# A change to a kernel

A Trainium2 kernel in raw Bass. Each change is traced through the code before it is run; then its result is given, and at the end why.

## The inputs

From the reference program:

~~~python
kernel_name = 'mk_prb_d2_jaxref_r4_c7d531'
~~~

The reference program's inputs, by name, type and shape:

~~~text
L0_attn_hidden_states: float32 [4, 1024, 256]
L0_attn_alpha: float32 [1, 1, 256]
L0_attn_fc_w: float32 [256, 256]
L0_attn_fc_b: float32 [256]
L0_attn_fc_r_w: float32 [256, 256]
L0_attn_fc_r_b: float32 [256]
L0_attn_fc_i_w: float32 [256, 256]
L0_attn_fc_i_b: float32 [256]
L0_attn_fc_gate_w: float32 [256, 256]
L0_attn_fc_gate_b: float32 [256]
L0_attn_norm_w: float32 [256]
L0_attn_norm2_w: float32 [256]
L0_attn_mlp_gate_w: float32 [768, 256]
L0_attn_mlp_gate_b: float32 [768]
L0_attn_mlp_fc_w: float32 [768, 256]
L0_attn_mlp_fc_b: float32 [768]
L0_attn_out_w: float32 [256, 768]
L0_attn_out_b: float32 [256]
L0_ffn_fast_b: float32 [16, 16]
L0_ffn_w_fc: float32 [1024, 256]
L0_ffn_w_proj: float32 [256, 1024]
L0_ffn_u: float32 [1024, 16]
L0_ffn_v: float32 [16, 256]
L0_ffn_gate: float32 []
L1_attn_norm_w: float32 [256]
L1_attn_skip_w: float32 [512, 256]
L1_attn_in_w: float32 [512, 256]
L1_attn_conv_w: float32 [512, 4]
L1_attn_conv_b: float32 [512]
L1_attn_wd1: float32 [64, 512]
L1_attn_wd2: float32 [512, 64]
L1_attn_wd2_b: float32 [512]
L1_attn_wB: float32 [16, 512]
L1_attn_wC: float32 [16, 512]
L1_attn_A_log: float32 [512, 16]
L1_attn_W_D: float32 [512]
L1_attn_out_w: float32 [256, 512]
L1_ffn_gate_w: float32 [256, 8]
L1_ffn_gate_b: float32 [8]
L1_ffn_w1: float32 [8, 256, 2048]
L1_ffn_b1: float32 [8, 2048]
L1_ffn_w2: float32 [8, 1024, 256]
L1_ffn_b2: float32 [8, 256]
~~~

## The kernel

This version passes the check below. Parts that the changes do not touch are left out, as marked.

~~~python
import math
from contextlib import ExitStack
import concourse.bass as bass
from concourse import mybir
P = 128
F32 = mybir.dt.float32
F32R = mybir.dt.float32r
BF16 = mybir.dt.bfloat16
I32 = mybir.dt.int32
U32 = mybir.dt.uint32
ALU = mybir.AluOpType
ACT = mybir.ActivationFunctionType
# ... lines 13 to 15 left out
D = 256
KD = D // P
T = 512
NCH = NTOK // T
CPS = SEQ // T
SUB = T // P
MLP = 768
KM = MLP // P
HID = 1024
KH = HID // P
# ... lines 26 to 30 left out
V0 = {}
_at = 0
for _name, _n in (("r_b", KD), ("i_b", KD), ("hs_b", KD), ("gate_b", KD), ("mg_b", KM), ("mf_b", KM),
                  ("norm_w", KD), ("norm2_w", KD), ("alpha", KD)):
    V0[_name] = _at
    _at += _n
NV0 = _at
def identity(pool, tile, done):
    pool.memset(tile[:, :], 0.0).then_inc(done, 1)
    pool.wait_ge(done, 1)
    pool.affine_select(out=tile[:, :], in_=tile[:, :], compare_op=ALU.not_equal, fill=1.0, base=0,
                       pattern=[[-1, P]], channel_multiplier=1).then_inc(done, 1)
NE = 8
TOPK = 2
FF = 1024
KF = FF // P
NJ = NTOK // P
NPICK = TOPK * NJ
S = 256
NT = (NTOK * TOPK + NE * (S - 1)) // S
assert NT % 2 == 1
NSLOT = NT * S
# ... lines 53 to 59 stand in the diff
    for name, times in steps:
        first[name] = n
# ... lines 62 to 68 stand in the diff
LR = 6 * RANK
def layer0(nc, dram):
    for name, shape in (("rec", (NSLOT, REC)), ("ext", (P, NJ, EXT))):
        dram[name] = nc.dram_tensor("scratch_" + name, shape, F32, kind="Internal").ap()
    order = ([f"F{m}" for m in range(FMS)] + ["MS"] + [f"F{m}" for m in range(FMS, FRB)] + ["RB"]
             + [f"F{m}" for m in range(FRB, KH)])
    gates_at = len(order)
    for m in range(KM):
        order += [f"MG{m}", f"MF{m}"] + {MLATE: ["N0", "N1", "Q0", "Q1"], MLATE + 1: ["L"]}.get(m, [])
    order += [f"O{s}" for s in range(SUB)] + ["HT0", "HT1", "XT0", "XT1", "R0", "R1", "I0", "I1", "ZX", "H0", "H1", "GA0", "GA1"]
    late = ("N0", "N1", "Q0", "Q1", "L")
    uses, place = [0] * BANKS, {}
    for p, g in enumerate(order):
        b = (p if p < gates_at else p + 4) % BANKS
        place[g] = (b, uses[b])
        uses[b] += 1
    skips = [sum(1 for g in order[:order.index("HT0")] if place[g][0] == b) for b in range(BANKS)]
    for g in late:
        place[g] = (place[g][0], place[g][1] + uses[place[g][0]])
    with ExitStack() as ctx:
# ... lines 89 to 94 left out
        w_mh, w_ml = (sb(n, [P, KD, 2 * MLP], F32R) for n in ("w_mh", "w_ml"))
        w_t = sb("w_t", [P, KD, HID], F32R)
        w_o = sb("w_o", [P, KM, D])
        w_j = sb("w_j", [P, KH, D], F32R)
        scale_j = sb("scale_j", [P, 1, D])
        scale_col = sb("scale_col", [P, 2, KH])
# ... lines 101 to 103 left out
        vec = sb("vec", [P, NV0])
        brow = sb("brow", [P, D])
# ... lines 106 to 112 left out
        ident = sb("ident", [P, P])
# ... lines 114 to 124 left out
        x1, xres = both_x[:, 0], both_x[:, 1]
# ... lines 126 to 140 left out
        qT = sb("qT", [P, KD, T])
        oT = qT
        quad = sb("quad", [P, 4 * KD, T])
        hs2 = quad[:, 0:KD]
# ... lines 145 to 148 left out
        fTh, fTl = (sb(n, [P, KH, T], F32R) for n in ("fTh", "fTl"))
# ... lines 150 to 155 left out
        w_m = mT[:].rearrange("p (k a) t -> p k (a t)", k=KD)
        w_f = normed1[:].rearrange("p a s d -> p a (s d)")
        abs_j = both_x[:].rearrange("p a s d -> p (a s) d")
# ... lines 159 to 164 left out
        keep = sb("keep", [P, 1])
        filled = [sem(f"filled{i}") for i in range(BANKS)]
        drained = [sem(f"drained{i}") for i in range(BANKS)]
        small_in, wf_in, wp_in, wj_in, wm_in, wo_in = (sem("small_in"), sem("wf_in"), sem("wp_in"), sem("wj_in"), sem("wm_in"),
                                                       sem("wo_in"))
        x_in, vec_in = sem("x_in"), sem("vec_in")
        xres_in = sem("xres_in")
# ... lines 172 to 175 left out
        s_prepa, p_prep = sem("s_prepa"), sem("p_prep")
# ... lines 177 to 179 left out
        s_xTh, s_xb = sem("s_xTh"), sem("s_xb")
# ... lines 181 to 187 left out
        s_scan = sem("s_scan")
        s_carry = sem("s_carry")
        s_og = sem("s_og")
# ... lines 191 to 216 left out
        small_loads = [(low_v[:], dram["low_v"]), (low_b[:], dram["low_b"]),
                       *((low_u[k * RANK:(k + 1) * RANK], dram["low_u"]) for k in range(LR // RANK)),
                       (low_g[:], dram["low_g"].to_broadcast([P, 1]))]
        small_all = 16 * len(small_loads)
        late_loads = [(w_o[:], dram["w_o"]), (brow[:], dram["out_b"].to_broadcast([P, D])),
                      (gb[:], dram["gate_b"].to_broadcast([P, 8])), (gw[:], dram["gate_w"])]
# ... lines 223 to 226 left out
        def _(sp_):
            sp_.dma_start(xt[:], rows(dram["x"], 0)).then_inc(x_in, 16)
            sp_.dma_start(vec[:], dram["vec0"]).then_inc(vec_in, 16)
# ... lines 230 to 233 left out
            sp_.dma_start(abs_j, dram["w_j"]).then_inc(wj_in, 16)
            sp_.dma_start(w_m, dram["w_m"]).then_inc(wm_in, 16)
# ... lines 236 to 253 left out
            def chunk(c, more, head=False):
                wait_drained(sp_, f"O{SUB - 1}", c - 1)
                sp_.dma_start(xres, rows(dram["x"], c)).then_inc(xres_in, 16)
                if not head:
                    store(c - 1)
                if more:
                    wait_filled(sp_, "HT1", c)
                    sp_.dma_start(xt[:], rows(dram["x"], c + 2)).then_inc(x_in, 16)
            chunk(0, True, True)
            with sp_.Fori(0, NCH - 2) as c:
                chunk(c + 1, True)
            chunk(NCH - 1, False)
# ... lines 266 to 269 left out
            sp_.wait_ge(zero_out, 16 * (NT + 1))
            for s in (x1p_out, xn1_out, xrT_out):
                sp_.wait_ge(s, 16 * NCH + 16)
        @block.gpsimd
        def _(pool):
            identity(pool, ident, s_id)
            for tile, value in ((inv_d, 1.0 / D), (inv_h, 1.0 / HID), (neghalf, -0.5),
                                (carry, 0.0), (keep, 1.0), (eps_ln, EPS_LN)):
                pool.memset(tile[:], value).then_inc(s_const, 1)
            pool.memset(empty[:], 0.0).then_inc(s_zero, 1)
            pool.wait_ge(s_zero, 1)
            pool.iota(empty[:, :, D].bitcast(I32), pattern=[[P, S // P]], base=0, channel_multiplier=1).then_inc(s_zero, 1)
            pool.wait_ge(s_const, 6)
            def row_scales(sm, mvt, done, base, eps_rms):
                var = mvt[:, :, 1]
                pool.tensor_tensor(sm[:, 0], var, eps_ln[:], ALU.add).then_inc(done, 1)
                pool.tensor_scalar(sm[:, 1], var, 1.0 + eps_rms, eps_rms * EPS_LN, ALU.mult, ALU.add).then_inc(done, 1)
                pool.wait_ge(done, base + 2)
                pool.tensor_tensor(sm[:, 2:4], sm[:, 0:2], neghalf[:], ALU.pow).then_inc(done, 1)
# ... lines 289 to 305 stand in the diff
            act.wait_ge(vec_in, 16)
            al = vec[:, V0["alpha"]:V0["alpha"] + KD]
            act.activation(sp[:, 0], al, ACT.Abs).then_inc(s_prepa, 1)
            act.wait_ge(s_prepa, PREPA["abs"])
            act.activation(sp[:, 1], sp[:, 0], ACT.Exp, scale=-1.0).then_inc(s_prepa, 1)
            act.wait_ge(s_prepa, PREPA["exp"])
            act.activation(sp[:, 2], sp[:, 1], ACT.Ln, bias=1.0).then_inc(s_prepa, 1)
            act.wait_ge(wf_in, 16)
            for a in range(2):
                act.activation(abs_f[:, :, a], wf_parts[:, :, a], ACT.Abs).then_inc(s_prepa, 1)
            act.wait_ge(wp_in, 16)
            for a in range(2):
                for k in range(KD):
                    act.activation(w_ph[:, k, a * T:(a + 1) * T], w_p[:, k, a * T:(a + 1) * T], ACT.Copy,
                                   scale=vec[:, V0["norm_w"] + k:V0["norm_w"] + k + 1]).then_inc(s_prepa, 1)
            for a in range(2):
                act.activation(wf_parts[:, :, a], wf_parts[:, :, a], ACT.Sign).then_inc(s_prepa, 1)
            def turned_x(c):
                for k in range(KD):
                    wait_filled(act, f"XT{k}", c)
                    act.activation(xnTh[:, k], ps(f"XT{k}")[:], ACT.Copy).then_inc(s_xTh, 1)
            def gates(c, names):
                for name, dst, b, f in (("R", rT, "r_b", ACT.Sigmoid), ("I", iT, "i_b", ACT.Sigmoid),
# ... lines 329 to 335 left out
                    for k in range(KD):
                        wait_filled(act, f"{name}{k}", c)
                        inc_drained(act.activation(dst[:, k], ps(f"{name}{k}")[:], f,
                                                   bias=vec[:, V0[b] + k:V0[b] + k + 1]), f"{name}{k}")
            def turned_zx(c):
                wait_filled(act, "ZX", c)
                act.activation(zx[:], ps("ZX")[0:LR], ACT.Copy).then_inc(s_zx, 1)
            act.wait_ge(small_in, small_all)
            act.wait_ge(p_prep, PREPT["z"])
            for g in range(3):
                act.activation(z_hl[:, :, g, 0], bank[0][:, 0:KD * RANK].rearrange("p (k r) -> p k r", k=KD), ACT.Copy,
                               scale=low_g[:, 0:1]).then_inc(s_prepa, 1)
            turned_x(-1)
            act.wait_ge(wj_in, 16)
            act.activation(w_j[:], abs_j, ACT.Sign).then_inc(s_prepa, 1)
            act.wait_ge(s_prepa, PREPA["sign_j"])
            act.activation(abs_j, abs_j, ACT.Abs).then_inc(s_prepa, 1)
            act.wait_ge(s_prepd, PREPD["w_pl"] + 2 * KD - 1)
            gates(-1, ("R", "I"))
            def relu(ms, c, head):
                for m in ms:
                    wait_filled(act, f"F{m}", c)
                    if m == 2 and not head:
                        act.wait_ge(xn1_out, c * 16)
                    inc_drained(act.activation(relu_f[m], ps(f"F{m}")[:], ACT.Relu, scale=scale_col[:, 0, m:m + 1]), f"F{m}")
                    wait_drained(act, f"F{m}", c)
                    act.activation(relu_f[m], relu_f[m], ACT.Square).then_inc(s_fsq, 1)
            def high_f(ms, c):
                for m in ms:
                    act.wait_ge(s_fsq, c * KH + (m + 1))
                    act.activation(fTh[:, m], relu_f[m], ACT.Copy).then_inc(s_fh, 1)
            def decay(c):
                for k in range(KD):
                    wait_drained(act, f"R{k}", c)
                    if k == 0:
                        act.wait_ge(s_scan, (c + 1) * KD + KD)
                    act.activation(aT[:, k], rT[:, k], ACT.Exp, scale=ca[:, k:k + 1]).then_inc(s_a, 1)
            def root(c):
                for k in range(KD):
                    act.wait_ge(s_a2, c * KD + (KD + k + 1))
                    act.activation(qT[:, k], qT[:, k], ACT.Sqrt, bias=1.0, scale=-1.0).then_inc(s_q, 1)
            def turned_q(c):
                for k in range(KD):
                    wait_filled(act, f"Q{k}", c)
                    inc_drained(act.activation(xr1T[:, k], ps(f"Q{k}")[:], ACT.Copy), f"Q{k}")
            act.wait_ge(s_prepd, PREPD["ca"] + 2)
# ... lines 382 to 399 stand in the diff
                    if m >= 2:
                        wait_drained(act, f"MF{m - 2}", c)
                    inc_drained(act.activation(mg[:, m % 2], ps(g)[:], ACT.Gelu,
                                               bias=vec[:, V0["mg_b"] + m:V0["mg_b"] + m + 1]), g)
                    high_f(range(2 * m, min(2 * m + 2, KH)), c)
                    if m == MLATE and not head:
                        turned_q(c - 1)
                if more:
                    turned_x(c)
                    gates(c, ("R", "I"))
                    decay(c)
                    turned_zx(c)
                    root(c)
                    gates(c, ("GA",))
            chunk(0, True, True)
            with act.Fori(0, NCH - 2) as c:
                chunk(c + 1, True)
            chunk(NCH - 1, False)
            act.wait_ge(xrT_out, NCH * 16)
            turned_q(NCH - 1)
        @block.vector
        def _(dve):
# ... lines 422 to 442 left out
            dve.wait_ge(s_prepa, PREPA["ln"])
            al = vec[:, V0["alpha"]:V0["alpha"] + KD]
            dve.tensor_scalar(sp[:, 0], al, 0.0, None, ALU.max).then_inc(s_prepd, 1)
            dve.wait_ge(s_prepd, PREPD["ca"])
            dve.tensor_tensor(sp[:, 1], sp[:, 0], sp[:, 2], ALU.add).then_inc(s_prepd, 1)
            dve.wait_ge(s_prepd, PREPD["ca"] + 1)
            dve.tensor_scalar(ca[:], sp[:, 1], -8.0, None, ALU.mult).then_inc(s_prepd, 1)
            def low_wp(a):
                cols = slice(a * T, (a + 1) * T)
                for k in range(KD):
                    dve.wait_ge(s_prepa, PREPA["w_ph"] + a * KD + k)
                    dve.scalar_tensor_tensor(out=w_pl[:, k, cols], in0=w_p[:, k, cols],
                                             scalar=vec[:, V0["norm_w"] + k:V0["norm_w"] + k + 1], in1=f32(w_ph[:, k, cols]),
# ... lines 456 to 471 left out
            def candidate(c):
                for k in range(KD):
                    wait_filled(dve, f"H{k}", c)
                    wait_drained(dve, f"I{k}", c)
                    inc_drained(dve.scalar_tensor_tensor(
                        out=tT[:, k], in0=ps(f"H{k}")[:], scalar=vec[:, V0["hs_b"] + k:V0["hs_b"] + k + 1],
                        in1=iT[:, k], op0=ALU.add, op1=ALU.mult), f"H{k}")
# ... lines 479 to 482 left out
            def x_sums(c):
                for k in range(KD):
                    wait_drained(dve, f"XT{k}", c)
                    dve.tensor_tensor(hs2[:, k], f32(xnTh[:, k]), f32(xnTl[:, k]), ALU.add).then_inc(s_xsum, 1)
            dve.sem_inc(s_scan, KD)
            dve.sem_inc(s_carry, 3)
# ... lines 489 to 491 left out
            def masked(a):
                dve.wait_ge(s_prepd, PREPD["half_f"] + a)
                dve.tensor_tensor(abs_f[:, :, a], abs_f[:, :, a], half_f[:, a:a + 1].to_broadcast([P, KD, T]),
                                  ALU.is_gt).then_inc(s_prepd, 1)
            def ternary(a):
                dve.wait_ge(s_prepd, PREPD[f"mask_{a}"])
                dve.wait_ge(s_prepa, PREPA["sign_f"] + a)
# ... lines 499 to 505 left out
            for g in range(3):
                dve.wait_ge(s_prepa, PREPA["z_h"] + 2)
# ... lines 508 to 515 left out
            dve.tensor_scalar(scale_col[:, 0], bank[0][:, 0:KH], 2.0, None, ALU.mult).then_inc(s_prepd, 1)
            dve.wait_ge(s_prepd, PREPD["scale_col"])
            dve.reciprocal(scale_col[:, 1], scale_col[:, 0]).then_inc(s_prepd, 1)
            squares(-1)
            candidate(-1)
            low_zx(-1)
            dve.wait_ge(p_prep, PREPT["spread"])
            for a in range(2):
                half = slice(a * T, (a + 1) * T)
                dve.tensor_tensor(low_u[:, half], low_u[:, half], bank[1 + a][0:LR], ALU.mult).then_inc(s_prepd, 1)
            x_sums(-1)
            dve.wait_ge(s_const, 6)
            def low_u_rows():
                dve.wait_ge(s_prepa, PREPA["u_h"])
                dve.tensor_tensor(u_hl[4 * RANK:LR], low_u[4 * RANK:LR], f32(u_hl[4 * RANK:LR]), ALU.subtract).then_inc(s_prepd, 1)
            def ternary_j():
                dve.wait_ge(p_prep, PREPT["mean_j"])
                dve.tensor_scalar(scale_j[:, 0], ps("N0")[:, 0:D], 1e-5, None, ALU.max).then_inc(s_prepd, 1)
                dve.tensor_scalar(half_j[:, 0], ps("N0")[:, 0:D], 1e-5, 0.5, ALU.max, ALU.mult).then_inc(s_prepd, 1)
                dve.wait_ge(s_prepd, PREPD["scale_j"] + 1)
                dve.tensor_tensor(abs_j, abs_j, half_j.to_broadcast([P, KH, D]), ALU.is_gt).then_inc(s_prepd, 1)
                dve.wait_ge(s_prepd, PREPD["mask_j"])
# ... lines 538 to 544 stand in the diff
            def rows_out(c):
                dve.wait_ge(s_st1, c * 9 + 9)
                dve.wait_ge(s_pw1, c * 3 + 3)
                dve.wait_ge(xn1_out, c * 16 + 16)
                centre(x1, mv1, small1, s_l1, xn1, xr1)
            def sums_out(c):
                dve.wait_ge(s_l1, c * 12 + 8)
                for s in range(SUB):
                    dve.tensor_tensor(x1[:, s], x1[:, s], xn1[:, s], ALU.add).then_inc(s_l1, 1)
            def turned_n(c):
                for k in range(KD):
                    wait_filled(dve, f"N{k}", c)
                    inc_drained(dve.tensor_copy(xn1T[:, k], ps(f"N{k}")[:]), f"N{k}")
            def logits(c):
                wait_filled(dve, "L", c)
                inc_drained(dve.tensor_tensor(lg[:, bass.ds(c * SUB, SUB), :], ps("L")[:, 0:SUB * 8].rearrange("p (s e) -> p s e", e=8),
                                              gb[:].rearrange("p (o e) -> p o e", o=1).to_broadcast([P, SUB, 8]),
                                              ALU.add), "L")
            def chunk(c, more, head=False):
                for k in range(KD):
                    dve.wait_ge(s_q, c * KD + (k + 1))
                    wait_drained(dve, f"H{k}", c - 1)
                    dve.tensor_tensor(tT[:, k], tT[:, k], qT[:, k], ALU.mult).then_inc(s_s, 1)
                if head:
                    low_u_rows()
                for k in range(KD):
                    dve.wait_ge(s_s, c * KD + (k + 1))
                    dve.wait_ge(s_carry, c * 3 + 3)
                    dve.tensor_tensor_scan(oT[:, k], aT[:, k], tT[:, k], carry[:, k:k + 1],
                                           ALU.mult, ALU.add).then_inc(s_scan, 1)
# ... lines 575 to 583 stand in the diff
                    dve.wait_ge(s_og, c * KD + (k + 1))
                    dve.wait_ge(s_xsum, c * KD + (k + 1))
                    dve.tensor_tensor(hs2[:, k], oT[:, k], hs2[:, k], ALU.add).then_inc(s_hs2, 1)
# ... lines 587 to 601 stand in the diff
                        inc_drained(ins, "RB")
                        wait_drained(dve, "RB", c)
                    else:
                        ins.then_inc(s_h2, 1)
                        dve.wait_ge(s_h2, c + 1)
                    dve.tensor_tensor(h2l[:, k], sq[:, k], f32(h2h[:, k]), ALU.subtract).then_inc(s_h2l, 1)
                if more:
                    dve.wait_ge(x_in, c * 16 + 32)
                    statistics(xt, stats, mv, s_st, c * 9 + 9)
                for m in range(KM):
                    wait_filled(dve, f"MF{m}", c)
                    wait_drained(dve, f"MG{m}", c)
                    inc_drained(dve.scalar_tensor_tensor(
                        out=mT[:, m], in0=ps(f"MF{m}")[:], scalar=vec[:, V0["mf_b"] + m:V0["mf_b"] + m + 1],
                        in1=mg[:, m % 2], op0=ALU.add, op1=ALU.mult), f"MF{m}")
                    for j in range(2 * m, min(2 * m + 2, KH)):
                        dve.wait_ge(s_fh, c * KH + (j + 1))
                        dve.tensor_tensor(fTl[:, j], relu_f[j], f32(fTh[:, j]), ALU.subtract).then_inc(s_fl, 1)
                    if head and m == MLATE:
                        ternary_j()
                    if not head and m == MLATE - 2:
                        dve.wait_ge(s_fl, c * KH + KH // 2)
                        rows_out(c - 1)
                    if not head and m == MLATE - 1:
                        sums_out(c - 1)
                    if not head and m == MLATE:
                        turned_n(c - 1)
                    if not head and m == KM - 1:
                        logits(c - 1)
                if more:
                    dve.wait_ge(s_st, c * 9 + 18)
                    dve.wait_ge(s_pw, c * 3 + 6)
                    centre(xt, mv, small, s_ln, xn, hn, [0])
                dve.wait_ge(s_xb, c + 1)
                dve.wait_ge(x1p_out, c * 16 + 16)
                for s in range(SUB):
                    wait_filled(dve, f"O{s}", c)
                    if s >= 2:
                        dve.wait_ge(s_x1, c * SUB + (s - 1))
                    dve.tensor_tensor(tern_out[:, s % 2], ps(f"O{s}")[:, D:2 * D], scale_j[:, 0], ALU.mult).then_inc(s_to, 1)
                    inc_drained(dve.tensor_tensor(x1[:, s], ps(f"O{s}")[:, 0:D], xres[:, s], ALU.add), f"O{s}")
                    dve.wait_ge(s_to, c * SUB + (s + 1))
                    wait_drained(dve, f"O{s}", c)
                    dve.tensor_tensor(x1[:, s], x1[:, s], tern_out[:, s % 2], ALU.add).then_inc(s_x1, 1)
                    if more and s + 1 < SUB:
                        centre(xt, mv, small, s_ln, xn, hn, [s + 1])
                if more:
                    turned_h(c)
                dve.wait_ge(s_x1, c * SUB + SUB)
# ... lines 651 to 660 stand in the diff
            chunk(NCH - 1, False)
            rows_out(NCH - 1)
            sums_out(NCH - 1)
            turned_n(NCH - 1)
            logits(NCH - 1)
        @block.tensor
        def _(pe):
            mm = pe.matmul
            pe.wait_ge(s_const, 6)
            pe.wait_ge(s_id, 2)
            for a in range(2):
                pe.wait_ge(s_prepa, PREPA["abs_f"] + a)
                for k in range(KD):
                    last = mm(bank[1 + a][:], inv_d[:], abs_f[:, k, a], start=(k == 0), stop=(k == KD - 1))
                last.then_inc(p_prep, 1)
            pe.wait_ge(small_in, small_all)
            for k in range(KD):
                last = mm(bank[0][:, k * RANK:(k + 1) * RANK], low_v[:, k * P:(k + 1) * P], low_b[:], start=True, stop=True)
            last.then_inc(p_prep, 1)
# ... lines 680 to 694 left out
            def turn(g, src, k, c):
                wait_bank(pe, g, c)
                for s in range(SUB):
                    last = pe.transpose(ps(g)[:, s * P:(s + 1) * P], src[:, s, k * P:(k + 1) * P], ident[:])
                inc_filled(last, g)
            def mean_columns():
                wait_drained(pe, "R1", -1)
                pe.wait_ge(s_prepd, PREPD["half_f"] + 1)
                for m in range(KH):
                    at = m % (KH // 2) * P
                    last = mm(bank[0][:, m:m + 1], half_f[:, m // (KH // 2), at:at + P], ident[:, 0:1], start=True, stop=True)
                last.then_inc(p_prep, 1)
            def spread():
                pe.wait_ge(s_prepd, PREPD["scale_col"] + 1)
                for m in range(KH):
                    at = m % (KH // 2) * P
                    if m % (KH // 2) == 0:
                        wait_drained(pe, f"I{m // (KH // 2)}", -1)
                    last = mm(bank[1 + m // (KH // 2)][0:LR, at:at + P], scale_col[:, 1, m:m + 1].to_broadcast([P, LR]),
                              ident[:], start=True, stop=True)
# ... lines 715 to 759 left out
            def mean_j():
                wait_bank(pe, "N0", -1)
                pe.wait_ge(s_prepa, PREPA["abs_j"])
                for k in range(KH):
                    last = mm(ps("N0")[:, 0:D], inv_h[:], abs_j[:, k], start=(k == 0), stop=(k == KH - 1))
# ... lines 765 to 780 left out
            def chunk(c, more, head=False):
                def h2_ready(part, k):
                    pe.wait_ge((s_h2h, s_h2l)[part], c * KD + (k + 1))
                for m in range(KH):
                    if head and m == 0:
                        pe.wait_ge(s_prepd, PREPD["u_s"] + 1)
                    if m == FMS:
# ... lines 788 to 794 left out
                    if m == FRB:
                        wait_bank(pe, "RB", c)
                        pe.wait_ge(s_rinv, c + 1)
                        for s in range(SUB):
                            last = mm(ps("RB")[:, s * P:(s + 1) * P], rinv[:, s:s + 1].to_broadcast([P, P]), ident[:], start=True,
# ... lines 800 to 802 left out
                    if m in (0, KH // 2):
                        pe.wait_ge(s_prepd, PREPD[f"tern_{m // (KH // 2)}"])
# ... lines 805 to 815 left out
                for g, cols in pair:
                    wait_bank(pe, g, c)
                    for k in range(KD):
                        h2_ready(0, k)
                        mm(ps(g)[:], w_mh[:, k, cols], h2h[:, k], start=(k == 0), stop=False)
                        mm(ps(g)[:], w_ml[:, k, cols], h2h[:, k], start=False, stop=False)
                for g, cols in pair:
                    for k in range(KD):
                        h2_ready(1, k)
                        last = mm(ps(g)[:], w_mh[:, k, cols], h2l[:, k], start=False, stop=(k == KD - 1))
                    inc_filled(last, g)
                for m in range(1, KM):
                    for j, name in enumerate(("MG", "MF")):
                        if head and name + str(m) == 'MF5':
                            pe.wait_ge(s_prepd, PREPD["scale_j"] + 1)
                        product(f"{name}{m}", (w_mh, w_ml), slice(j * MLP + m * P, j * MLP + (m + 1) * P), (h2h, h2l), KD, c)
                    if m == MLATE and head:
                        mean_j()
                        skip(late[:4], -1)
                    elif m == MLATE:
                        turned_rows(c - 1)
                    if m == MLATE + 1 and head:
                        skip(late[4:], -1)
                    elif m == MLATE + 1:
                        router(c - 1)
                pe.wait_ge(s_hs2, c * KD + KD)
                pe.wait_ge(s_wj, 1)
                pe.wait_ge(wo_in, late_all)
                for s in range(SUB):
                    wait_bank(pe, f"O{s}", c)
# ... lines 846 to 852 stand in the diff
                        mm(tern, fTh[:, m, cols], w_j[:, m], start=False, stop=False, skip_group_check=True)
                        mm(tern, fTl[:, m, cols], w_j[:, m], start=False, stop=False, skip_group_check=True)
                    for m in range(KM):
                        if s == 0:
                            wait_drained(pe, f"MF{m}", c)
                        last = mm(out, mT[:, m, cols], w_o[:, m], start=False, stop=(m == KM - 1), skip_group_check=True)
                    inc_filled(last, f"O{s}")
                if more:
                    project(c)
                else:
                    skip(order[order.index("HT0"):], c)
            chunk(0, True, True)
            with pe.Fori(0, NCH - 2) as c:
                chunk(c + 1, True)
            chunk(NCH - 1, False)
            skip([g for g in order[:order.index("N0")]], NCH)
            turned_rows(NCH - 1)
            skip([g for g in order[order.index("Q1") + 1:order.index("L")]], NCH)
            router(NCH - 1)
E_IN = 512
KE = E_IN // P
NST = 16
DR = 64
# ... lines 876 to 885 left out
def mamba(nc, dram):
# ... lines 887 to 913 left out
    with ExitStack() as ctx:
# ... lines 915 to 933 left out
        vec = sb("vec", [P, NV1])
        A = sb("A", [P, KE * NST])
        ident = sb("ident", [P, P])
        sel = sb("sel", [3 * 2 * NST, NST], BF16)
        xr = sb("xr", [P, KD, T])
        xres = xr[:].rearrange("p k t -> p (k t)").rearrange("p (s d) -> p s d", d=D)
# ... lines 940 to 950 left out
        brow = drb[DR:DR + 2 * NST]
# ... lines 952 to 982 left out
        before, cmpt, texf, tex = part([P, NPICK, NE]), part([1, NT, NE]), part([1, NT]), part([1, NT], I32)
# ... lines 984 to 997 left out
        s_exp, s_bx, s_cb, s_scan, s_carry, s_hc, s_y = (sem("s_exp"), sem("s_bx"), sem("s_cb"), sem("s_scan"), sem("s_carry"),
# ... lines 999 to 1006 left out
        def conv_w(e, k):
            at = V1["conv_w"] + e * TAPS + k
            return vec[:, at:at + 1]
        def column(name, e):
            return vec[:, V1[name] + e:V1[name] + e + 1]
# ... lines 1012 to 1018 left out
        def _(sp):
            sp.dma_start(lg, dram["logits"]).then_inc(lg_in, 16)
            sp.dma_start(vec[:], dram["vec1"]).then_inc(vec_in, 16)
# ... lines 1022 to 1035 left out
            def load_res(p):
# ... lines 1037 to 1040 left out
                sp.dma_start(xres, dram["x1p"][p * T:(p + 1) * T, :].rearrange("(s p) d -> p s d", p=P)).then_inc(res_in, 16)
            def store_b(p):
                sp.wait_ge(s_row, p + 1)
                sp.dma_start(bT[p], brow[0:NST]).then_inc(b_out, 16)
            def load_b(G):
# ... lines 1046 to 1052 left out
                src = bT[p:p + 1, j * NG:(j + 1) * NG, :].to_broadcast([P, NG, T])
# ... lines 1054 to 1116 left out
        def _(pool):
            identity(pool, ident, s_id)
# ... lines 1119 to 1147 left out
            def extra(q, n):
# ... lines 1149 to 1153 left out
                if n == 16:
# ... lines 1155 to 1157 left out
                    pool.tensor_tensor(bcr, brow, bc3[p % 2][DR:DR + 2 * NST], ALU.subtract).then_inc(s_res, 1)
# ... lines 1159 to 1171 left out
                if n in (26, 30):
# ... lines 1173 to 1176 left out
                    pool.tensor_tensor(lw[:, cols], lw[:, cols], w[:, cols], ALU.add).then_inc(s_lw, 1)
                if n in (27, 31):
# ... lines 1179 to 1181 left out
                    pool.tensor_tensor(dl[p % 2][:, cols], lw[:, cols], dl[p % 2][:, cols], ALU.add).then_inc(s_dl, 1)
                if n == 28:
                    times_x(p, 0)
            def inputs(u):
# ... lines 1186 to 1195 left out
                pool.tensor_tensor(bx[:, u % NB], ux[:, cols], slot.to_broadcast([P, HALF, T]), ALU.mult).then_inc(s_bx, 1)
# ... lines 1197 to 1219 left out
        def _(act):
            act.wait_ge(vec_in, 16)
            act.activation(A[:], vec[:, V1["A_log"]:V1["A_log"] + KE * NST], ACT.Exp).then_inc(s_prep, 1)
            act.wait_ge(s_id, 2)
            for e in range(KE):
                for k in range(TAPS):
                    act.activation(taps[:, e * TAPS + k], ident[:], ACT.Copy, scale=conv_w(e, k)).then_inc(s_diag, 1)
            for e in range(KE):
                act.activation(diag[:, e], ident[:], ACT.Copy, scale=column("W_D", e)).then_inc(s_diag, 1)
            def take_in(p, e):
                wait_filled(act, f"IN{e}", p)
                act.activation(region(p, e), rb[:], ACT.Copy).then_inc(drained, 1)
# ... lines 1232 to 1236 left out
            def take_skip(p, s):
# ... lines 1238 to 1240 left out
                act.activation(sk[p % 2][:, s], rb[:], ACT.Copy).then_inc(drained, 1)
            def take_turn(p, e):
                wait_filled(act, f"T{e}", p)
                act.activation(y1[:, e], rb[:], ACT.Copy).then_inc(drained, 1)
# ... lines 1245 to 1250 left out
            def take_rows(p):
# ... lines 1252 to 1257 left out
                act.activation(brow, rb[DR:DR + 2 * NST], ACT.Copy).then_inc(s_row, 1)
                act.activation(bc3[p % 2][DR:DR + 2 * NST, :], rb[DR:DR + 2 * NST], ACT.Copy).then_inc(s_hi, 1)
                act.activation(dr, rb[0:DR], ACT.Copy).then_inc(drained, 1)
            def take_rest(p):
                act.wait_ge(s_res, p + 1)
                act.activation(bc2, bcr, ACT.Copy).then_inc(s_mid, 1)
                act.wait_ge(s_mid, 2 * p + 1)
                act.activation(bc3[p % 2][2 * NST:4 * NST, :], bc2, ACT.Copy).then_inc(s_mid, 1)
# ... lines 1266 to 1273 left out
            def take_out(p, j):
# ... lines 1275 to 1277 left out
                act.activation(mo[:], rb[:].rearrange("p (s d) -> p s d", s=2), ACT.Copy).then_inc(drained, 1)
            def extra(q, n):
# ... lines 1280 to 1297 left out
                if 0 <= p < NCH:
# ... lines 1299 to 1302 left out
                    if n in (20, 24):
# ... lines 1304 to 1306 left out
                        act.activation(both, both, ACT.Exp, scale=-1.0).then_inc(s_ez, 1)
# ... lines 1308 to 1320 left out
            def decay(u):
                q, n = u // NU, u % NU
                j = n // NST
                if n % NST == 0:
                    act.wait_ge(s_dl, 2 * q + j + 1)
                    act.wait_ge(s_A, 1)
                    if q % 2 == 1:
# ... lines 1328 to 1330 left out
                        act.activation(dec0[:, j], A[:, e * NST:(e + 1) * NST], ACT.Exp,
                                       scale=dl[q % 2][:, e, 0:1]).then_inc(s_dec, 1)
                if u >= NA:
                    act.wait_ge(s_scan, u - NA + 1)
                for i in range(HALF):
                    e = HALF * j + i
                    at = e * NST + n % NST
                    act.activation(da[u % NA][:, i, i:T], dl[q % 2][:, e, i:T], ACT.Exp, scale=A[:, at:at + 1]).then_inc(s_exp, 1)
            def resume(u):
                q, n = u // NU, u % NU
                j = n // NST
                if q % 2 == 1:
                    act.wait_ge(s_bx, u + 1)
                    act.wait_ge(s_carry, q // 2 * NU + n + 1)
                    act.wait_ge(s_dec, q // 2 * 2 + j + 1)
                    first_in = bx[:, u % NB, 1, 0:1]
                    act.activation(first_in, carry[:, n % NST, HALF * j + 1:HALF * j + 2], ACT.Identity, bias=first_in,
                                   scale=dec0[:, j, n % NST:n % NST + 1]).then_inc(s_fix, 1)
            def keep(u):
                q, n = u // NU, u % NU
                if q % 2 == 0:
# ... lines 1352 to 1355 left out
                    act.activation(carry[:, n % NST, HALF * j:HALF * (j + 1)], hh[:, u % 2, :, T - 1], ACT.Copy).then_inc(s_carry, 1)
# ... lines 1357 to 1366 left out
            for u in range(STEPS):
                if u + 2 < STEPS:
                    decay(u + 2)
                keep(u)
# ... lines 1371 to 1377 left out
            act.activation(mo2, da[0][:, 0].rearrange("p (s d) -> p s d", s=2), ACT.Copy).then_inc(drained, 1)
        @block.vector
        def _(dve):
# ... lines 1381 to 1386 left out
            def over(row, k):
                return row.rearrange("p (o n) -> p o n", o=1).to_broadcast([row.shape[0], k, row.shape[1]])
# ... lines 1389 to 1397 left out
            for k in range(KD):
                dve.tensor_scalar(w_si[:, k], w_si[:, k], vec[:, V1["norm_w"] + k:V1["norm_w"] + k + 1], None,
# ... lines 1400 to 1406 left out
            picks = pick.rearrange("p k (j o) -> p (k j) o", o=1).to_broadcast([P, NPICK, NE])
            step(dve.tensor_tensor(oh, picks, over(io_e, NPICK), ALU.is_equal))
            dve.wait_ge(s_ex, 1)
            step(dve.tensor_scalar(ex[:, 2], ex[:, 1], 1.0, None, ALU.add))
# ... lines 1411 to 1418 left out
            for e in range(NE):
                step(dve.tensor_tensor_scan(incl[:, e], onesrow, tot[:, e], 0.0, ALU.mult, ALU.add), False)
            dve.wait_ge(s_d, done[0])
            step(dve.tensor_tensor(cmp, over(io_m, NE), incl[:, :, NPICK - 1:NPICK].to_broadcast([P, NE, TMAX]), ALU.is_lt))
            step(dve.tensor_reduce(nt, cmp, AX_X, ALU.add))
            step(dve.tensor_tensor_scan(tend, ones[:, 0:NE], nt, 0.0, ALU.mult, ALU.add))
# ... lines 1425 to 1427 left out
            step(dve.tensor_tensor(before, ps_before.rearrange("p (a e) -> p a e", e=NE),
                                   incl.rearrange("p e a -> p a e"), ALU.add))
            step(dve.tensor_tensor(before, before, over(base, NPICK), ALU.add))
            step(dve.tensor_tensor(before, before, oh, ALU.mult))
            step(dve.tensor_reduce(dstf, before, AX_X, ALU.add))
            step(dve.tensor_copy(dst[:], dstf))
            step(dve.tensor_tensor(cmpt, io_t.rearrange("p (t o) -> p t o", o=1).to_broadcast([1, NT, NE]),
                                   over(tend[0:1, :], NT), ALU.is_ge))
            step(dve.tensor_reduce(texf, cmpt, AX_X, ALU.add))
# ... lines 1437 to 1439 left out
            for j in range(2):
# ... lines 1441 to 1445 left out
                dve.tensor_tensor(lw[:, cols], lw[:, cols], w[:, cols], ALU.add).then_inc(s_lw, 1)
                dve.wait_ge(s_lw, j + 1)
                dve.tensor_tensor(dl[0][:, cols], lw[:, cols], dl[0][:, cols], ALU.add).then_inc(s_dl, 1)
# ... lines 1449 to 1461 left out
            for u in range(STEPS):
# ... lines 1463 to 1467 left out
                if u >= 2 and ((u - 2) // NU) % 2 == 0:
                    dve.wait_ge(s_carry, (u - 2) // NU // 2 * NU + (u - 2) % NU + 1)
# ... lines 1470 to 1472 left out
                dve.tensor_tensor_scan(hh[:, u % 2].rearrange("p i t -> p (i t)"), da[u % NA][:].rearrange("p i t -> p (i t)"),
                                       bx[:, u % NB].rearrange("p i t -> p (i t)"),
                                       0.0 if q % 2 == 0 else carry[:, n % NST, HALF * j:HALF * j + 1],
                                       ALU.mult, ALU.add).then_inc(s_scan, 1)
# ... lines 1477 to 1482 left out
                dve.tensor_tensor(hc[:, u % 4], hh[:, u % 2],
                                  cb[:].rearrange("p (o t) -> p o t", o=1).to_broadcast([P, HALF, T]), ALU.mult).then_inc(s_hc, 1)
# ... lines 1485 to 1490 left out
        def _(pe):
# ... lines 1492 to 1498 left out
            def piece(g, p):
# ... lines 1500 to 1519 left out
                elif g[0] == "T":
                    e = int(g[1:])
                    pe.wait_ge(s_y1, 2 * p + e // HALF + 1)
                    for s in range(SUB):
                        last = pe.transpose(rb[:, s * P:(s + 1) * P], y1T[:, s, e % HALF * P:(e % HALF + 1) * P], ident[:])
# ... lines 1525 to 1534 left out
                else:
# ... lines 1536 to 1538 left out
                    for s in (2 * j, 2 * j + 1):
                        at = slice((s % 2) * D, (s % 2 + 1) * D)
                        mm(to[:, at], ident[:], xres[:, s], start=(s % 2 == 0), stop=False, skip_group_check=True)
                        for e in range(KE):
                            last = mm(to[:, at], y1[:, e, s * P:(s + 1) * P], w_out[:, e],
                                      start=False, stop=(e == KE - 1 and s % 2 == 1), skip_group_check=True)
# ... lines 1545 to 1550 left out
            def spread(u):
# ... lines 1552 to 1559 left out
                mm(cb[:], sel[:, at:at + 1].to_broadcast([3 * 2 * NST, P]), bc3[q % 2][:], start=True, stop=True).then_inc(s_cb, 1)
# ... lines 1561 to 1570 left out
            for u in range(STEPS):
# ... lines 1572 to 1576 left out
                if n % NST == 0:
# ... lines 1578 to 1580 left out
                    for s in range(SUB):
                        for i in range(HALF):
                            e = HALF * j + i
                            mm(y[:, s, i * P:(i + 1) * P], xs[q % 2][:, e, s * P:(s + 1) * P], diag[:, e],
                               start=(s % 2 + i == 0), stop=False, skip_group_check=True)
                for s in range(SUB):
                    for i in range(HALF):
                        last = mm(y[:, s, i * P:(i + 1) * P], hc[:, u % 4, i, s * P:(s + 1) * P], ident[:], is_transpose=True,
                                  start=False, stop=(n % NST == NST - 1 and s % 2 + i == 2), skip_group_check=True)
# ... lines 1590 to 1598 left out
def experts(nc, dram):
    with ExitStack() as ctx:
# ... lines 1601 to 1610 left out
        ident = sb("ident", [P, P])
# ... lines 1612 to 1643 left out
        def tiles(eng, tile):
            tile(0, 0, 0, True)
            with eng.Fori(0, NT // 2 - 1) as g:
# ... lines 1647 to 1654 left out
        def weigh(pool, t):
# ... lines 1656 to 1659 left out
            pool.tensor_tensor(yo[i][:], yo[i][:], share[i][:].to_broadcast([P, NS, D]), ALU.mult).then_inc(s_yw, 1)
# ... lines 1661 to 1663 left out
            for s in range(NS):
                pool.indirect_dma_start(dram["mo"][:, :], bass.IndirectOffsetOnAxis(ap=place[i][:, s:s + 1], axis=0),
                                        yo[i][:, s, :], None, compute_op=ALU.add).then_inc(y_out[i], 16)
        @block.gpsimd
        def _(pool):
            identity(pool, ident, s_id)
# ... lines 1670 to 1672 left out
            for t in range(NT):
# ... lines 1674 to 1683 left out
                pool.tensor_tensor(share[i][:], share[i][:], xg[i][:, :, D + 1:D + 2], ALU.add).then_inc(s_w, 1)
# ... lines 1685 to 1688 left out
        def _(sp):
# ... lines 1690 to 1704 left out
            def load_b2(t, i):
# ... lines 1706 to 1708 left out
                sp.dma_start(b2[i][:], dram["b2"][bass.ds(e, 1), :].to_broadcast([P, D])).then_inc(b2_in[i], 16)
            load_rows(0, 0)
            sp.dma_start(tex[:], dram["tex"]).then_inc(tex_in, 16)
            sp.dma_start(texb[:], dram["tex"].to_broadcast([P, NT])).then_inc(texb_in, 16)
# ... lines 1713 to 1726 left out
            with sp.Fori(0, NT // 2 - 2) as g:
# ... lines 1728 to 1741 left out
        def _(act):
            def high(t, g, i, mm):
# ... lines 1744 to 1746 left out
                act.activation(piece(w1h[i], mm), piece(w1[i], mm), ACT.Copy).then_inc(s_wh, 1)
                act.wait_ge(s_o, t * KF + (O0 - 2 * KF + 2 * mm + 2))
                act.activation(w2h[i][:, 2 * mm:2 * mm + 2], w2[i][:, 2 * mm:2 * mm + 2], ACT.Copy).then_inc(s_wh, 1)
            def high_rows(t, i):
                act.wait_ge(s_turn, t + (X0 + 1))
                act.wait_ge(s_h, t * KF + (H0 - KF))
                act.activation(xTh[i][:], turned[i][:], ACT.Copy).then_inc(s_xT, 1)
            def high_mid(t, i, m):
                act.wait_ge(s_ac, t * KF + (AC0 + m + 1))
                act.wait_ge(s_o, t * KF + (O0 - 2 * KF + m + 1))
                act.activation(ach[i][:, m], ac[:, m % 2], ACT.Copy).then_inc(s_ah, 1)
# ... lines 1758 to 1777 left out
        def _(dve):
# ... lines 1779 to 1801 left out
            def rows_out(t, g, i):
# ... lines 1803 to 1805 left out
                dve.tensor_tensor(yo[i][:], obank[i][:],
                                  b2[i][:].rearrange("p (o d) -> p o d", o=1).to_broadcast([P, NS, D]), ALU.add).then_inc(s_y, 1)
            def tile(t, g, i, follows):
                for m in range(KF):
                    dve.wait_ge(s_sg, t * KF + (m + 1))
                    dve.wait_ge(s_al, t * KF + (AL0 + m - 1))
                    dve.scalar_tensor_tensor(out=ac[:, m % 2], in0=hbank[m % HR][:, 0], scalar=b1[i][:, m:m + 1],
                                             in1=sg[:, m % 2], op0=ALU.add, op1=ALU.mult).then_inc(s_ac, 1)
# ... lines 1814 to 1827 left out
            with dve.Fori(0, NT // 2 - 1) as g:
# ... lines 1829 to 1834 left out
        def _(pe):
            mm = pe.matmul
            pe.wait_ge(s_id, 2)
            def turn(t, g, i):
# ... lines 1839 to 1841 left out
                for k in range(KD):
                    for s in range(NS):
                        last = pe.transpose(turned[i][:, k, s * P:(s + 1) * P], xg[i][:, s, k * P:(k + 1) * P], ident[:])
                last.then_inc(s_turn, 1)
            def first(t, i, m):
# ... lines 1847 to 1849 left out
                for j in range(2):
                    cols = slice(j * FF + m * P, j * FF + (m + 1) * P)
                    for k in range(KD):
                        for p, (w, x) in enumerate(((w1h, xTh), (w1h, xTl), (w1l, xTh))):
                            last = mm(hbank[m % HR][:, j], w[i][:, k, cols], x[i][:, k],
                                      start=(p == 0 and k == 0 and j == 0), stop=(p == 2 and k == KD - 1 and j == 1),
                                      skip_group_check=True)
                last.then_inc(s_h, 1)
            def second(t, i, m):
# ... lines 1859 to 1861 left out
                for s in range(NS):
                    for p, (a, w) in enumerate(((ach, w2h), (ach, w2l), (acl, w2h))):
                        last = mm(obank[i][:, s], a[i][:, m, s * P:(s + 1) * P], w[i][:, m], start=(m + s + p == 0),
                                  stop=(p == 2 and m == KF - 1 and s == NS - 1), skip_group_check=True)
# ... lines 1866 to 1887 left out
def kernel(**inputs):
# ... lines 1889 to 1900 left out
    arrays = {
        "x": np.concatenate([g("hidden_states").reshape(NTOK, D), np.zeros((T, D), np.float32)]),
        "w_p": blocks(np.concatenate([g("fc_r_w"), g("fc_i_w"), g("fc_w"), g("fc_gate_w")]).T),
        "w_m": blocks(np.concatenate([g("mlp_gate_w"), g("mlp_fc_w")]).T),
# ... lines 1905 to 1907 left out
        "vec0": np.concatenate([cols(v) for v in (g("fc_r_b"), g("fc_i_b"), g("fc_b"), g("fc_gate_b"), g("mlp_gate_b"),
                                                  g("mlp_fc_b"), g("norm_w"), g("norm2_w"), g("alpha").reshape(-1))], axis=1),
# ... lines 1910 to 1944 left out
~~~

## The check

Each version is built for the chip and then run in the instruction-level simulator with its race detector on. The run must end, and the outputs must be finite and agree with the reference within bounds. A version can fail by a data race, a semaphore race, a deadlock, NaN or inf, wrong values, a read of memory that it has not written, or a refusal by the build. The simulator fills memory that was never written with NaN and refuses most reads of bytes that still belong to an earlier tile.

## Change 1, to the kernel above

~~~diff
--- before.py
+++ after.py
@@ -53,7 +53,7 @@
 TMAX = NTOK // S
 EXT = 4
 REC = D + EXT
-FMS, FRB = 6, 7
+FMS, FRB, FROOT = 6, 7, 4
 MLATE = 3
 def counted(*steps):
     first, n = {}, 1
@@ -62,7 +62,7 @@
         n += times
     return first
 PREPA = counted(("abs", 1), ("exp", 1), ("ln", 1), ("abs_f", 2), ("w_ph", 2 * KD), ("sign_f", 2), ("z_h", 3), ("sign_j", 1),
-                ("abs_j", 1), ("u_h", 1), ("w_mh", KD))
+                ("abs_j", 1), ("w_mh_0", 1), ("u_h", 1), ("w_mh_1", 1))
 PREPT = counted(("mean_f", 2), ("z", 1), ("mean_col", 1), ("spread", 1), ("mean_j", 1))
 PREPD = counted(("eps", 1), ("ca", 3), ("w_pl", 2 * KD), ("half_f", 2), ("z_l", 3), ("mask_0", 1), ("tern_0", 1),
                 ("mask_1", 1), ("tern_1", 1), ("scale_col", 2), ("u_s", 2), ("u_l", 1), ("scale_j", 2), ("mask_j", 1))
@@ -289,17 +289,23 @@
             pool.wait_ge(s_st, 9)
             row_scales(small, mv, s_pw, 0, EPS_RMS0)
             pool.wait_ge(wo_in, late_all)
-            def chunk(c, more):
+            def residual(c):
+                pool.wait_ge(xres_in, c * 16 + 16)
+                pool.tensor_tensor(xres, xres, brow[:].rearrange("p (o d) -> p o d", o=1).to_broadcast([P, SUB, D]),
+                                   ALU.add).then_inc(s_xb, 1)
+            def chunk(c, more, head=False):
+                if not head:
+                    residual(c)
                 if more:
                     pool.wait_ge(s_st, c * 9 + 18)
                     row_scales(small, mv, s_pw, c * 3 + 3, EPS_RMS0)
-                pool.wait_ge(xres_in, c * 16 + 16)
-                pool.tensor_tensor(xres, xres, brow[:].rearrange("p (o d) -> p o d", o=1).to_broadcast([P, SUB, D]),
-                                   ALU.add).then_inc(s_xb, 1)
+                if head:
+                    residual(c)
                 pool.wait_ge(s_st1, c * 9 + 9)
                 row_scales(small1, mv1, s_pw1, c * 3, EPS_RMS1)
-            with pool.Fori(0, NCH - 1) as c:
-                chunk(c, True)
+            chunk(0, True, True)
+            with pool.Fori(0, NCH - 2) as c:
+                chunk(c + 1, True)
             chunk(NCH - 1, False)
         @block.scalar
         def _(act):
@@ -382,18 +388,20 @@
             decay(-1)
             turned_zx(-1)
             root(-1)
+            def high_gates(k):
+                act.activation(w_mh[:, k], w_m[:, k], ACT.Copy,
+                               scale=vec[:, V0["norm2_w"] + k:V0["norm2_w"] + k + 1]).then_inc(s_prepa, 1)
+            act.wait_ge(wm_in, 16)
+            high_gates(0)
             act.wait_ge(s_prepd, PREPD["u_s"] + 1)
             act.activation(u_hl[:], low_u, ACT.Copy).then_inc(s_prepa, 1)
             gates(-1, ("GA",))
-            act.wait_ge(wm_in, 16)
-            for k in range(KD):
-                act.activation(w_mh[:, k], w_m[:, k], ACT.Copy,
-                               scale=vec[:, V0["norm2_w"] + k:V0["norm2_w"] + k + 1]).then_inc(s_prepa, 1)
+            high_gates(1)
             def chunk(c, more, head=False):
-                relu(range(FMS), c, head)
+                relu(range(FROOT), c, head)
                 wait_filled(act, "MS", c)
                 inc_drained(act.activation(rms[:], ps("MS")[:, 0:SUB], ACT.Sqrt, bias=eps0[:, 0:1]), "MS")
-                relu(range(FMS, KH), c, head)
+                relu(range(FROOT, KH), c, head)
                 for m in range(KM):
                     g = f"MG{m}"
                     wait_filled(act, g, c)
@@ -538,7 +546,7 @@
                 dve.wait_ge(s_prepa, PREPA["sign_j"])
                 dve.tensor_tensor(w_j[:], f32(w_j[:]), abs_j, ALU.mult).then_inc(s_wj, 1)
             def low_gates(k):
-                dve.wait_ge(s_prepa, PREPA["w_mh"] + k)
+                dve.wait_ge(s_prepa, PREPA[f"w_mh_{k}"])
                 dve.scalar_tensor_tensor(out=w_ml[:, k], in0=w_m[:, k],
                                          scalar=vec[:, V0["norm2_w"] + k:V0["norm2_w"] + k + 1], in1=f32(w_mh[:, k]),
                                          op0=ALU.mult, op1=ALU.subtract).then_inc(s_ml, 1)
@@ -575,9 +583,8 @@
                 for k in range(KD):
                     dve.wait_ge(s_scan, c * KD + (KD + k + 1))
                     dve.tensor_scalar(carry[:, k:k + 1], oT[:, k, T - 1:T], keep[:, 0:1], None, ALU.mult).then_inc(s_carry, 1)
-                dve.wait_ge(s_carry, c * 3 + 5)
-                dve.tensor_scalar(keep[:], keep[:], -1.0, 1.0, ALU.mult, ALU.add).then_inc(s_carry, 1)
-                for k in range(KD):
+                for k in range(KD):
+                    dve.wait_ge(s_carry, c * 3 + (k + 4))
                     wait_drained(dve, f"GA{k}", c - 1)
                     dve.tensor_tensor(oT[:, k], oT[:, k], gT[:, k], ALU.mult).then_inc(s_og, 1)
                 for k in range(KD):
@@ -587,15 +594,16 @@
                 for k in range(KD):
                     dve.wait_ge(s_hs2, c * KD + (k + 1))
                     dve.tensor_tensor(sq[:, k], hs2[:, k], hs2[:, k], ALU.mult).then_inc(s_sq, 1)
+                dve.wait_ge(s_carry, c * 3 + 5)
+                dve.tensor_scalar(keep[:], keep[:], -1.0, 1.0, ALU.mult, ALU.add).then_inc(s_carry, 1)
                 if head:
                     low_gates(0)
+                    low_gates(1)
                 wait_drained(dve, "MS", c)
                 dve.reciprocal(rinv[:], rms[:]).then_inc(s_rinv, 1)
                 wait_filled(dve, "RB", c)
                 for k in range(KD):
                     dve.tensor_tensor(h2h[:, k], hs2[:, k], ps("RB")[:], ALU.mult).then_inc(s_h2h, 1)
-                if head:
-                    low_gates(1)
                 for k in range(KD):
                     ins = dve.tensor_tensor(sq[:, k], hs2[:, k], ps("RB")[:], ALU.mult)
                     if k == KD - 1:
@@ -651,10 +659,10 @@
                 statistics(x1, stats1, mv1, s_st1, c * 9)
                 if more:
                     low_x(c)
+                    x_sums(c)
                     candidate(c)
                     squares(c)
                     low_zx(c)
-                    x_sums(c)
             chunk(0, True, True)
             with dve.Fori(0, NCH - 2) as c:
                 chunk(c + 1, True)
@@ -846,7 +854,8 @@
                     cols = slice(s * P, (s + 1) * P)
                     out, tern = ps(f"O{s}")[:, 0:D], ps(f"O{s}")[:, D:2 * D]
                     for k in range(KD):
-                        mm(out[:, k * P:(k + 1) * P], hs2[:, k, cols], ident[:], start=(k == 0), stop=False, skip_group_check=True)
+                        mm(out[:, k * P:(k + 1) * P], hs2[:, k, cols], ident[:], is_transpose=True, start=(k == 0), stop=False,
+                           skip_group_check=True)
                     for m in range(KH):
                         if s == 0:
                             pe.wait_ge(s_fl, c * KH + (m + 1))
~~~

### Trace

1. The diff, hunk by hunk.
- `FROOT = 4` is a new constant.
- `PREPA` splits `("w_mh", KD)` into `w_mh_0`, before `u_h`, and `w_mh_1`, after it.
- Pool: `residual(c)` becomes its own function. It runs before `row_scales(small…)` except at the head, and the loop is peeled. Touched: `xres`, `s_xb`, `s_pw`.
- ACT: `high_gates(0)` goes ahead of the `u_hl` copy and `high_gates(1)` follows `gates(-1, ("GA",))`. Touched: `w_mh`, `s_prepa`.
- ACT: the `MS` root moves from after F5 to after F3.
- DVE: `low_gates` waits on the new names.
- DVE: the `keep` flip moves behind the `sq` loop, and the `oT` gating waits per `k`.
- DVE: `low_gates(1)` moves up.
- DVE: `x_sums(c)` moves before `candidate(c)`.
- PE: the `hs2` matmuls into `O{s}` get `is_transpose=True`.

2. `PREPA` counts with KD = 2. abs 1, exp 2, ln 3, abs_f 4, w_ph 6, sign_f 10, z_h 12, sign_j 15, abs_j 16, w_mh_0 17, u_h 18, w_mh_1 19. ACT issues sign_j and abs_j, then `high_gates(0)` as increment 17, `u_hl` as 18 and `high_gates(1)` as 19. `gates` and `decay` do not touch `s_prepa` in the printed lines. `low_gates(0)` waits for 17, `low_gates(1)` for 19 and `low_u_rows` for 18. Every wait names its own producer. The only printed use of the old key `w_mh` was in `low_gates`; uses in left-out lines cannot be checked.

3. Can `act.wait_ge(wm_in, 16)`, now earlier, hang? SP issues `abs_j` and `w_m` on adjacent lines, with no wait between them. ACT has already passed `act.wait_ge(wj_in, 16)`, which the first of the two satisfies, so the second is issued. `w_m` is a view of `mT`, and `mT` is next written by DVE in the MF loop. DVE's wait for 19 comes before that, so both ACT reads are done. Closed.

4. Can `low_gates(1)` before `wait_drained(dve, "MS", c)` form a cycle? Increment 19 comes after ACT's `GA` gates and before ACT enters `chunk(0)`. DVE has already waited for `GA0` and `GA1` drained at c-1, so ACT needs nothing further from this point of DVE. `s_ml` still rises as k=0, then k=1. No cycle.

5. `MS` after F3: does PE need F4 or F5 drained before it can fill `MS`? With eight banks, consistent with the `p + 4` rule, F0..F5 sit in banks 0..5, MS in 6, F6 in 7, RB in 0, F7 in 1. The previous chunk's tail puts H0 in 4, H1 in 5, GA0 in 6 and GA1 in 7. F4 and F5 therefore wait for H0 and H1, drained by DVE's `candidate`, and MS waits for GA0, drained by ACT; all of that precedes the chunk. `MS` also depends on `sq`, and the DVE lines up to `sq` need `s_q`, the scan, GA and `s_xsum`, none of which depends on relu F4 or F5. RB reuses bank 0 and F7 bank 1, drained by F0 and F1, which ACT still does first. No deadlock.

6. Do the counts of F4 and F5 survive? `s_fsq` is still incremented in the order m = 0..7, because the two ranges are 0..3 and 4..7. `drained` is per bank, and MS (6), F4 (4) and F5 (5) share none. The `xn1_out` guard at m == 2 stays in the first range. `relu_f[4]` and `relu_f[5]` are only written later than before, and readers wait on `s_fsq` or `s_fh`. Could `rms` be overwritten while the previous `reciprocal` reads it? MS of c needs `sq` of c; PE waits for `s_rinv` of c-1 before RB of c-1, hence before MS of c. Ordered.

7. `keep` and `s_carry`. The base is 3 from `sem_inc`. In chunk 0 carry 0 makes 4, carry 1 makes 5 and the flip makes 6. In chunk 1 the scan waits for 6, and in chunk c for 3c+3, so the flip is complete. The new wait `c * 3 + (k + 4)` gives 4 for k=0 and 5 for k=1. Carry 0 reads `oT[:, 0, T-1:T]`, which the gating overwrites, and 4 marks that read complete. Could carry 1 produce the 4? Both are DVE instructions, and the Trainium skill states that VectorE's queue is strict FIFO, so carry 0 counts first. The flip's own wait for 3c+5 covers both reads of `keep`. The last chunk has the same numbers at c = NCH-1.

8. `x_sums(c)` before `candidate(c)` writes `hs2` sooner. Is PE still reading `hs2` for the O groups? The read lies in each `O{s}` group before `inc_filled(last, f"O{s}")`. DVE has executed `wait_filled(dve, f"O{s}", c)` for s = 0..3 earlier in the same chunk, and matmuls complete in program order, so all four groups' reads are over. DVE's own reads of `hs2` for `h2h` and `sq` were waited on through `s_h2h` and `s_h2l` by PE before or within the MG0 and MF0 groups, far earlier.

9. Its inputs: `wait_drained(dve, f"XT{k}", c)` closes on the `XT` drain, whose increment is in left-out lines. The prologue uses the same wait, and ACT's `turned_x` does not make it, so `low_x`, still ahead, is the natural maker. `s_xsum` counts are unchanged: -1 gives 2, chunk 0 gives 4. `candidate`, delayed, frees H0 and H1 before DVE leaves the chunk, which is all step 5 needs. Whether a temporary of `squares` or `low_zx` overlays `quad[:, 0:KD]` is not printed.

10. Pool. For c ≥ 1, `residual(c)` waits for `xres_in` at 16c+16. SP issues that load after `O3` of c-1 is drained, having passed `HT1` of c-1's predecessor loop trip, and `store(c-1)` comes after the load. Does Pool blocked here stall DVE into a circle? DVE needs `s_pw` at 3c+6 only after the MF loop of chunk c. SP's previous trip needs `store(c-2)`, whose rows DVE makes during chunk c-1, and `HT1` of c-1, filled after DVE's `turned_h` work in c-1. Both precede DVE's chunk c, so the load comes.

11. At the head `xres` overlays `abs_j`, so its load should come late; the old order (row scales first) is kept there. `s_xb` reaches c+1 as DVE waits. Peeling gives c = 0, then 1..NCH-2, then NCH-1: NCH trips as before. The overwrite of `xres` by the next load waits for `O3` drained, an increment attached to the add that reads `xres`. Ordered.

12. PE. `mm(out[:, k*P:(k+1)*P], hs2[:, k, cols], ident[:], is_transpose=True, start=(k == 0)…)` has a [128,128] fp32 stationary operand, an fp32 identity and an fp32 PSUM output; transposes write the input dtype, so the types agree. Do the later adds work? k=0 clears the 2 KiB bank's bits and writes columns 0..127. k=1 finds bits clear in columns 128..255 and overwrites. The Trainium skill's PSUM page says that an fp32 transpose sets its bits, unlike a bf16 one. Thus `mm(out, mT…, start=False)` adds onto both. `tern` columns 256..511 find clear bits and overwrite first.

13. The value written is `hs2.T`, as the product with the identity gave. `mamba` accumulates in the same form, with `hc` and `is_transpose=True, start=False` in a group mixed with ordinary matmuls, so the builder takes the mixed group.

14. Weighing. No count, bank or order breaks in the printed lines. The riskiest access is the earlier write of `hs2` against PE's O-group reads, closed by `wait_filled(dve, f"O{s}", c)`. Next is the transpose at the head of an accumulating group, closed by the fp32 bit rule. What remains is hidden aliasing of `quad` and unprinted uses of the old `PREPA` key. The forecast is a pass.

Verdict before the run: it passes the check (chance of passing: 84 in 100).

### Result

The version passed the check. It also gave the right result on a Trainium2 chip.

## Why change 1 passed

A near version failed with a data race:

~~~text
RaceCondition: Single-core race (core 0)
WRITE(qT) without proper synchronization with prior op READ(qT) which is DVE instruction #57, but this WRITE is only synchronized with DVE instructions through #56.
Prior Instruction I-797 : DVE TensorScalarPtr wait:S[s_scan]>=3 out=[dt.float32@carry_set:[[2, 128], [1, 1]]] in=[dt.float32@qT_set+511:[[1024, 128], [1, 1]], dt.float32@keep_set:[[1, 128], [1, 1]]] op0=AluOpType.mult reverse0=False op1=AluOpType.bypass reverse1=False apply_transpose=False is_tensor_scalar_addr=False is_scalar_tensor_tensor=False is_tensor_tensor_scan=False negate_second_output=False  update:S[s_carry]++1
[cut]
~~~

From that version to this one:

~~~diff
--- before.py
+++ after.py
@@ -585,4 +585,5 @@
                     dve.tensor_scalar(carry[:, k:k + 1], oT[:, k, T - 1:T], keep[:, 0:1], None, ALU.mult).then_inc(s_carry, 1)
                 for k in range(KD):
+                    dve.wait_ge(s_carry, c * 3 + (k + 4))
                     wait_drained(dve, f"GA{k}", c - 1)
                     dve.tensor_tensor(oT[:, k], oT[:, k], gT[:, k], ALU.mult).then_inc(s_og, 1)
~~~

The place most easily broken is the gating `dve.tensor_tensor(oT[:, k], oT[:, k], gT[:, k], ALU.mult)`. It overwrites the whole row, column `T - 1` included, which the carry instruction just before reads as `oT[:, k, T - 1:T]`. `oT` is `qT` under another name.

Before the change, `dve.wait_ge(s_carry, c * 3 + 5)` ahead of the `keep` flip stood before the gating, so both carry reads were complete. The change moves that wait and the flip behind the `sq` loop. The new `dve.wait_ge(s_carry, c * 3 + (k + 4))` replaces the protection: 4 and 5 at c = 0, one for each carry read.

The near version differs by that single line. Its message names a WRITE of `qT` not synchronized with a prior READ of `qT` at offset 511, waiting `s_scan` at 3 and incrementing `s_carry`. That is the k = 0 carry of chunk 0: 0·2 + 2 + 0 + 1 = 3. The writing instruction is cut from the message; in the code the next write of those bytes is the k = 0 gating, and the added wait stands directly before it.

The deciding rule comes from the message and the repair: an earlier read by DVE must be covered by a wait or an explicit drain before a later DVE write of the same bytes. Queue order alone did not satisfy the checker. The chip ran the passing version correctly; the near version on the chip is not run.

The trace in hindsight. The forecast was right. Step 7 decided it: it named the overwrite of `oT[:, 0, T-1:T]` by the gating and closed it with the waits for 4 and 5, the line whose absence the near version's message shows.

Step 10 is wrong in two details. Before it loads `xres` for c, SP has passed `HT1` of c-1 itself, through `wait_filled(sp_, "HT1", c)` in `chunk(c - 1)`, not that of an earlier trip. That `HT1` is filled after `turned_h` is also unsupported: PE's `turn` fills such a group, and the printed `turned_n`, `turned_x` and `turned_q` each wait for the fill, while `turned_h` is not printed. The conclusion stands, because `HT1` of c-1 does not depend on Pool's `residual(c)`.

Steps 2, 9 and 14 left unprinted uses of the old key `w_mh`, the `XT` drain and aliasing of `quad` open. The build and the passed run settle these for the simulator.

To carry over. When a wait and the instruction behind it are moved later on one engine, list every write that then precedes the wait and check that each still waits for the earlier reads of its bytes, as the per-`k` `s_carry` wait does here.
